# Reordered start-up of the cross-attention block: first layer-norm tiles, their DRAM round trip, and the conversion prologue

A Trainium2 kernel in raw Bass, reviewed for correctness before it was run.

## The reference

~~~python
import numpy as np
import jax
import jax.numpy as jnp
def _softmax(x, axis=-1):
    return jax.nn.softmax(x, axis=axis)
def _gelu(x):
    return jax.nn.gelu(x, approximate=True)
def _silu(x):
    return jax.nn.silu(x)
def _sigmoid(x):
    return jax.nn.sigmoid(x)
def _layernorm(x, axis=-1, eps=1e-05):
    m = jnp.mean(x, axis=axis, keepdims=True)
    v = jnp.var(x, axis=axis, keepdims=True)
    return (x - m) / jnp.sqrt(v + eps)
def _scatter_add(tgt, idx, src, axis=0):
    return tgt.at[idx].add(src)
def _segment_sum(src, seg, n):
    return jax.ops.segment_sum(src, seg, n)
kernel_name = 'mk_decoder_preln_d1_seqx_r8_83e1f4'
def setup_inputs(seed: int=0):
    np.random.seed(seed)
    _w = jnp.asarray
    def _rec_inputs():
        import jax
        import jax.numpy as jnp
        _rk = jax.random.key(seed)
        x = 7.22e-05 + 1 * jax.random.normal(jax.random.fold_in(_rk, 1), (64, 64, 256), jnp.float32)
        _lenS = 64 - jax.random.randint(jax.random.fold_in(_rk, 7), (64,), 0, max(1, 64 // 4) + 1, jnp.int32)
        _lenS2 = 64 - jax.random.randint(jax.random.fold_in(_rk, 8), (64,), 0, max(1, 64 // 4) + 1, jnp.int32)
        _ctx_2048P = jax.random.normal(jax.random.fold_in(_rk, 11), (64, 16, 256), jnp.float32)
        _ctx_2048c = jax.random.dirichlet(jax.random.fold_in(_rk, 511), 0.3 * jnp.ones((16,), jnp.float32), (64, 64))
        _ctx_2048t = jnp.einsum('bsk,bkd->bsd', _ctx_2048c, _ctx_2048P)
        _ctx_2048t = _ctx_2048t * jax.lax.rsqrt(jnp.mean(jnp.square(_ctx_2048t)) + 1e-12) * 0.953939
        ctx_2048 = 4.13588e-05 + 0.999923 * (_ctx_2048t + 0.3 * jax.random.normal(jax.random.fold_in(_rk, 611), (64, 64, 256), jnp.float32))
        return (x, ctx_2048)
    x, ctx_2048 = _rec_inputs()
    def _L0_attn_setup():
        import math
        import jax, jax.numpy as jnp
        import numpy as np
        H = 16
        HKV = 4
        HD = 128
        BASE = 10000.0
        def _rope_tables(L):
            inv_freq = 1.0 / BASE ** (jnp.arange(0, HD, 2, dtype=jnp.float32) / HD)
            pos = jnp.arange(L, dtype=jnp.float32)
            freqs = pos[:, None] * inv_freq[None, :]
            emb = jnp.concatenate([freqs, freqs], axis=-1)
            return (jnp.cos(emb)[None, :, None, :], jnp.sin(emb)[None, :, None, :])
        key = jax.random.key(seed)
        ks = jax.random.split(key, 5)
        B, L, D = (2, 256, 256)
        s = 0.02
        return {'x': jax.random.normal(ks[0], (B, L, D), jnp.float32), 'Wq': jax.random.normal(ks[1], (D, H * HD), jnp.float32) * s, 'Wk': jax.random.normal(ks[2], (D, HKV * HD), jnp.float32) * s, 'Wv': jax.random.normal(ks[3], (D, HKV * HD), jnp.float32) * s, 'Wo': jax.random.normal(ks[4], (H * HD, D), jnp.float32) * s}
    _L0_attn_all = _L0_attn_setup()
    _L0_attn_in = {k: v for k, v in _L0_attn_all.items() if k in ('Wq', 'Wk', 'Wv', 'Wo')}
    del _L0_attn_all
    def _L0_xattn_setup():
        import jax, jax.numpy as jnp
        import numpy as np
        N_HEAD = 8
        key = jax.random.key(seed)
        k1, k2, k3 = jax.random.split(key, 3)
        B, D, L = (4, 128, 256)
        q = jax.random.normal(k1, (B, D, L), dtype=jnp.float32)
        k = jax.random.normal(k2, (B, D, L), dtype=jnp.float32)
        v = jax.random.normal(k3, (B, D, L), dtype=jnp.float32)
        gamma = jnp.ones((), dtype=jnp.float32)
        return {'q': q, 'k': k, 'v': v, 'gamma': gamma}
    _L0_xattn_all = _L0_xattn_setup()
    _L0_xattn_in = {k: v for k, v in _L0_xattn_all.items() if k in ('gamma',)}
    del _L0_xattn_all
    def _L0_ffn_setup():
        import jax, jax.numpy as jnp
        import numpy as np
        E = 8
        TOP_K = 2
        H = 256
        I_MOE = 176
        I_SH = 704
        B, S = (2, 256)
        def _moe_forward(hidden_states, router_weight, gate_up_proj, down_proj, sh_gate_w, sh_up_w, sh_down_w, shared_gate_w):
            b, s, h = hidden_states.shape
            x = hidden_states.reshape(-1, h)
            shared = jnp.einsum('ti,hi->th', jax.nn.silu(x @ sh_gate_w.T) * (x @ sh_up_w.T), sh_down_w)
            logits = x @ router_weight.T
            probs = jax.nn.softmax(logits.astype(jnp.float32), axis=-1)
            top_v, top_i = jax.lax.top_k(probs, TOP_K)
            top_v = top_v / top_v.sum(axis=-1, keepdims=True)
            combine = (jax.nn.one_hot(top_i, E, dtype=top_v.dtype) * top_v[..., None]).sum(axis=1)
            out = jnp.zeros_like(x)
            for e in range(E):
                gu = x @ gate_up_proj[e].T
                gate, up = (gu[:, :I_MOE], gu[:, I_MOE:])
                cur = jax.nn.silu(gate) * up @ down_proj[e].T
                out = out + cur * combine[:, e:e + 1]
            out = out + jax.nn.sigmoid(x @ shared_gate_w.T) * shared
            return out.reshape(b, s, h)
        key = jax.random.key(seed)
        ks = jax.random.split(key, 8)
        scale = 0.02
        return {'hidden_states': jax.random.normal(ks[0], (B, S, H), dtype=jnp.float32), 'router_weight': jax.random.normal(ks[1], (E, H), dtype=jnp.float32) * scale, 'gate_up_proj': jax.random.normal(ks[2], (E, 2 * I_MOE, H), dtype=jnp.float32) * scale, 'down_proj': jax.random.normal(ks[3], (E, H, I_MOE), dtype=jnp.float32) * scale, 'sh_gate_w': jax.random.normal(ks[4], (I_SH, H), dtype=jnp.float32) * scale, 'sh_up_w': jax.random.normal(ks[5], (I_SH, H), dtype=jnp.float32) * scale, 'sh_down_w': jax.random.normal(ks[6], (H, I_SH), dtype=jnp.float32) * scale, 'shared_gate_w': jax.random.normal(ks[7], (1, H), dtype=jnp.float32) * scale}
    _L0_ffn_all = _L0_ffn_setup()
    _L0_ffn_in = {k: v for k, v in _L0_ffn_all.items() if k in ('router_weight', 'gate_up_proj', 'down_proj', 'sh_gate_w', 'sh_up_w', 'sh_down_w', 'shared_gate_w')}
    del _L0_ffn_all
    return {'x': x, 'ctx_2048': ctx_2048, 'L0_attn_Wq': _L0_attn_in['Wq'], 'L0_attn_Wk': _L0_attn_in['Wk'], 'L0_attn_Wv': _L0_attn_in['Wv'], 'L0_attn_Wo': _L0_attn_in['Wo'], 'L0_xattn_gamma': _L0_xattn_in['gamma'], 'L0_ffn_router_weight': _L0_ffn_in['router_weight'], 'L0_ffn_gate_up_proj': _L0_ffn_in['gate_up_proj'], 'L0_ffn_down_proj': _L0_ffn_in['down_proj'], 'L0_ffn_sh_gate_w': _L0_ffn_in['sh_gate_w'], 'L0_ffn_sh_up_w': _L0_ffn_in['sh_up_w'], 'L0_ffn_sh_down_w': _L0_ffn_in['sh_down_w'], 'L0_ffn_shared_gate_w': _L0_ffn_in['shared_gate_w']}
def reference(x, ctx_2048, L0_attn_Wq, L0_attn_Wk, L0_attn_Wv, L0_attn_Wo, L0_xattn_gamma, L0_ffn_router_weight, L0_ffn_gate_up_proj, L0_ffn_down_proj, L0_ffn_sh_gate_w, L0_ffn_sh_up_w, L0_ffn_sh_down_w, L0_ffn_shared_gate_w):
    import jax
    import jax.numpy as jnp
    def _L0_attn_ref(x, Wq, Wk, Wv, Wo):
        import math
        import jax, jax.numpy as jnp
        import numpy as np
        H = 16
        HKV = 4
        HD = 128
        BASE = 10000.0
        def _rope_tables(L):
            inv_freq = 1.0 / BASE ** (jnp.arange(0, HD, 2, dtype=jnp.float32) / HD)
            pos = jnp.arange(L, dtype=jnp.float32)
            freqs = pos[:, None] * inv_freq[None, :]
            emb = jnp.concatenate([freqs, freqs], axis=-1)
            return (jnp.cos(emb)[None, :, None, :], jnp.sin(emb)[None, :, None, :])
        B, L, D = x.shape
        q = (x @ Wq).reshape(B, L, H, HD)
        k = (x @ Wk).reshape(B, L, HKV, HD)
        v = (x @ Wv).reshape(B, L, HKV, HD)
        rep = H // HKV
        k = jnp.repeat(k, rep, axis=2)
        v = jnp.repeat(v, rep, axis=2)
        cos, sin = _rope_tables(L)
        q = q * cos + jnp.roll(q, shift=1, axis=-1) * sin
        k = k * cos + jnp.roll(k, shift=1, axis=-1) * sin
        q = q.transpose(0, 2, 1, 3)
        k = k.transpose(0, 2, 1, 3)
        v = v.transpose(0, 2, 1, 3)
        attn = jnp.einsum('bhqd,bhkd->bhqk', q, k) / math.sqrt(HD)
        attn = jax.nn.softmax(attn, axis=-1)
        out = jnp.einsum('bhqk,bhkd->bhqd', attn, v)
        out = out.transpose(0, 2, 1, 3).reshape(B, L, H * HD)
        return out @ Wo
    def _L0_xattn_ref(q, k, v, gamma):
        import jax, jax.numpy as jnp
        import numpy as np
        N_HEAD = 8
        B, Dq, Lq = q.shape
        Dv, Lk = (v.shape[-2], v.shape[-1])
        h = N_HEAD
        dq = Dq // h
        dv = Dv // h
        qh = q.reshape(B, h, dq, Lq)
        kh = k.reshape(B, h, dq, Lk)
        vh = v.reshape(B, h, dv, Lk)
        scale = 1.0 / jnp.sqrt(jnp.asarray(dq, dtype=q.dtype))
        qk = jnp.einsum('bhdq,bhdl->bhql', qh, kh) * scale
        sm = jax.nn.softmax(qk, axis=-1)
        ret = jnp.einsum('bhql,bhdl->bhdq', sm, vh)
        ret = ret.reshape(B, Dv, Lq)
        return gamma * ret
    def _L0_ffn_ref(hidden_states, router_weight, gate_up_proj, down_proj, sh_gate_w, sh_up_w, sh_down_w, shared_gate_w):
        import jax, jax.numpy as jnp
        import numpy as np
        E = 8
        TOP_K = 2
        H = 256
        I_MOE = 176
        I_SH = 704
        B, S = (2, 256)
        def _moe_forward(hidden_states, router_weight, gate_up_proj, down_proj, sh_gate_w, sh_up_w, sh_down_w, shared_gate_w):
            b, s, h = hidden_states.shape
            x = hidden_states.reshape(-1, h)
            shared = jnp.einsum('ti,hi->th', jax.nn.silu(x @ sh_gate_w.T) * (x @ sh_up_w.T), sh_down_w)
            logits = x @ router_weight.T
            probs = jax.nn.softmax(logits.astype(jnp.float32), axis=-1)
            top_v, top_i = jax.lax.top_k(probs, TOP_K)
            top_v = top_v / top_v.sum(axis=-1, keepdims=True)
            combine = (jax.nn.one_hot(top_i, E, dtype=top_v.dtype) * top_v[..., None]).sum(axis=1)
            out = jnp.zeros_like(x)
            for e in range(E):
                gu = x @ gate_up_proj[e].T
                gate, up = (gu[:, :I_MOE], gu[:, I_MOE:])
                cur = jax.nn.silu(gate) * up @ down_proj[e].T
                out = out + cur * combine[:, e:e + 1]
            out = out + jax.nn.sigmoid(x @ shared_gate_w.T) * shared
            return out.reshape(b, s, h)
        return _moe_forward(hidden_states, router_weight, gate_up_proj, down_proj, sh_gate_w, sh_up_w, sh_down_w, shared_gate_w)
    x = x + _L0_attn_ref(_layernorm(x, axis=-1), L0_attn_Wq, L0_attn_Wk, L0_attn_Wv, L0_attn_Wo)
    x = x + _L0_xattn_ref(_layernorm(x, axis=-1), ctx_2048, ctx_2048, L0_xattn_gamma)
    x = x + _L0_ffn_ref(_layernorm(x, axis=-1), L0_ffn_router_weight, L0_ffn_gate_up_proj, L0_ffn_down_proj, L0_ffn_sh_gate_w, L0_ffn_sh_up_w, L0_ffn_sh_down_w, L0_ffn_shared_gate_w)
    return x
_drawn_inputs = setup_inputs
def setup_inputs(seed=0):
    import zlib
    import numpy as np
    out = dict(_drawn_inputs(seed))
    spreads = {}
    factors = {'L0_attn_Wq': 8.0,
     'L0_attn_Wk': 8.0,
     'L0_ffn_router_weight': 8.0,
     'L0_ffn_gate_up_proj': 7.826,
     'L0_ffn_down_proj': 7.833,
     'L0_ffn_sh_gate_w': 5.606,
     'L0_ffn_sh_up_w': 5.529,
     'L0_ffn_sh_down_w': 5.554,
     'L0_ffn_shared_gate_w': 8.0}
    for name, (base, spread) in spreads.items():
        noise = np.random.default_rng([zlib.crc32(name.encode()), seed]).standard_normal(out[name].shape)
        drawn = base * np.exp(spread * noise) if base else spread * noise
        out[name] = jnp.asarray(drawn.astype(out[name].dtype))
    for name, factor in factors.items():
        out[name] = (out[name] * factor).astype(out[name].dtype)
    return out
~~~

## The kernel before

This version passed the check below.

Parts that the change does not touch are left out, as marked.

~~~python
from contextlib import ExitStack
import numpy as np
import concourse.bass as bass
from concourse import mybir
F32 = mybir.dt.float32
F16 = mybir.dt.float16
ALU = mybir.AluOpType
ACT = mybir.ActivationFunctionType
AX = mybir.AxisListType
P = 128
SEQS, L, D = 64, 64, 256
T = SEQS * L
TILES = T // P
KT = D // P
H, HKV, HD = 16, 4, 128
REP = H // HKV
GT = 4
GN = GT * P
GROUPS = TILES // GT
EPS = 1e-5
S_X, S_W, S_VO = 64.0, 256.0, 2048.0
S_V = 64.0
S_Y, S_C = 16.0, 16.0
S_H, S_CMB = 8.0, 256.0
XH, XD, XJ = 8, 8, 4
XS = XH // XJ
MAXROW = 3 * XD
E, I_MOE, I_SH = 8, 176, 704
MT = -(-(E * I_MOE + I_SH) // P)
HID = MT * P
WC_CHUNKS = 14
CH = 1024
GU_OFF, DN_OFF, RT_OFF = 0, KT * 2 * HID, KT * 2 * HID + MT * D
# ... lines 34 to 47 left out
def ln_rstd(nc, pool, mv, rstd, half, have, count, added, nth, done, setup, scale=1.0, waits=()):
    wait_apart(pool, setup, (have, count), *waits)
    nc.gpsimd.tensor_scalar(rstd[:, :], mv[:, :, 1], EPS, scale ** -2, ALU.add, ALU.mult).then_inc(added, 1)
    pool.wait_ge(added, nth)
    nc.gpsimd.tensor_tensor(rstd[:, :], rstd[:, :], half, ALU.pow).then_inc(done, 1)
def ln_normalise(nc, dve, src, dst, mv, rstd, j, done):
    nc.vector.tensor_scalar(dst, src, mv[:, j, 0:1], rstd[:, j:j + 1], ALU.subtract, ALU.mult).then_inc(done, 1)
# ... lines 55 to 58 left out
def block_a(nc, X, ident, a):
    with ExitStack() as ctx:
        def sb(name, shape, dt=F32):
            return ctx.enter_context(nc.sbuf_tensor(name, shape, dt))
        def sem(name):
            return ctx.enter_context(nc.semaphore(name))
        NCH = 10
        WH = sb("a_wh", [P, NCH, CH], F16)
        WL = sb("a_wl", [P, NCH, CH], F16)
# ... lines 68 to 70 left out
        NST = 4
# ... lines 72 to 83 left out
        V = sb("a_v", [P, 2, GT, HKV * HD])
# ... lines 85 to 90 left out
        B = [ctx.enter_context(nc.psum_tensor(f"a_bank{n}", [P, 512], F32)) for n in range(8)]
# ... lines 92 to 105 left out
        LAST = GROUPS - 1
        SETUP = (v_zero, 3)
# ... lines 108 to 121 left out
        def _(sp):
# ... lines 123 to 127 left out
            for c in range(NCH):
# ... lines 129 to 131 left out
                if c < GROUPS - 1:
                    sp.dma_start(X[:, (c + 1) * GT:(c + 2) * GT, :], xg[c + 1]).then_inc(x_in[c + 1], 16)
        @block.gpsimd
        def _(pool):
            nc.gpsimd.memset(half[:, :], -0.5).then_inc(v_zero, 1)
            for s in range(2):
                pool.wait_ge(v_zero, s + 1)
                nc.gpsimd.memset(V[64 * (1 - s):64 * (1 - s) + 64, s, :, :], 0.0).then_inc(v_zero, 1)
            pool.wait_ge(v_zero, 3)
            ln_rstd(nc, pool, mv, rstd, half[:, :], ln_mv, GT, ln_add, 1, ln_rs, SETUP)
            def body(i, last):
                def rotate_k(j):
                    pool.wait_ge(k_mul, 4 * i + j + 1)
                    if j >= 2:
                        pool.wait_ge(k_tr, 8 * i + 2 * (j - 1))
                    else:
                        pool.wait_ge(k_tr, 8 * i)
                    b = j % 2
                    nc.gpsimd.tensor_tensor(kext[:, b, :, 0:HD], kmul[:, b, 0], kmul[:, b, 1], ALU.add).then_inc(k_wrap, 1)
                    wait_apart(pool, SETUP, (k_wrap, 4 * i + j + 1))
                    nc.gpsimd.tensor_copy(kext[:, b, :, HD:HD + 1], kext[:, b, :, 0:1]).then_inc(k_ext, 1)
                def normalise(kv):
                    for u in range(2):
                        n = 8 * i + 2 * kv + u
                        pool.wait_ge(s_rec, n + 1)
                        if kv >= 1:
                            pool.wait_ge(p_tr, n - 1)
                        else:
                            pool.wait_ge(p_tr, 8 * i)
                        nc.gpsimd.tensor_tensor(pn[:, u].rearrange("p (g k) -> p g k", k=L), pr[:, u].rearrange("p (g k) -> p g k", k=L),
                                                sm[:, u, 2, :].unsqueeze(2).to_broadcast([P, 8, L]), ALU.mult).then_inc(p_ok, 1)
                for j in range(GT):
# ... lines 164 to 172 left out
        def _(act):
            for c in range(NCH):
                act.wait_ge(wa_in[c % NST], 16 * (c // NST + 1))
                scale = S_VO if c == 1 or c >= 6 else S_W
                nc.scalar.activation(WH[:, c], stage[:, c % NST], ACT.Copy, scale=scale).then_inc(w_hi, 1)
                if c == 1:
# ... lines 179 to 181 left out
            def body(i, last):
# ... lines 183 to 194 left out
                def copy_scores(kv):
                    for u in range(2):
                        n = 8 * i + 2 * kv + u
                        act.wait_ge(s_mm, n + 1)
                        if kv >= 1:
                            act.wait_ge(s_tr, n - 1)
                        else:
                            act.wait_ge(s_tr, 8 * i)
                        nc.scalar.activation(st[:, u], B[2 + u][:, :], ACT.Copy).then_inc(s_copy, 1)
# ... lines 204 to 207 left out
                def copy_pT(kv):
                    for u in range(2):
                        n = 8 * i + 2 * kv + u
                        act.wait_ge(p_tr, n + 1)
                        if kv >= 1:
                            act.wait_ge(pv, 2 * (n - 1))
                        else:
                            act.wait_ge(pv, 16 * i)
                        nc.scalar.activation(pT[:, u], B[4 + u][:, :], ACT.Copy).then_inc(p_T, 1)
# ... lines 217 to 227 left out
                for kv in range(HKV):
                    copy_scores(kv)
                    if kv == 0:
                        copy_v(2)
                        exps(0)
                        copy_v(3)
                    else:
                        out_hi(kv - 1, 0)
                        exps(kv)
# ... lines 237 to 244 left out
        def _(dve):
# ... lines 246 to 258 left out
            for c in range(NCH):
                dve.wait_ge(w_hi, c + 1)
                scale = S_VO if c == 1 or c >= 6 else S_W
                nc.vector.scalar_tensor_tensor(WL[:, c], stage[:, c % NST], scale, WH[:, c], ALU.mult, ALU.subtract).then_inc(w_lo, 1)
                if c == 1:
# ... lines 264 to 267 left out
            def body(i, last):
                def multiply_k(j):
                    b = j % 2
                    dve.wait_ge(k_proj, 4 * i + j + 1)
                    if j >= 2:
                        dve.wait_ge(k_wrap, 4 * i + j - 1)
                    else:
                        dve.wait_ge(k_wrap, 4 * i)
                    k = B[j % 2][:, :].rearrange("p (h d) -> p h d", h=HKV)
# ... lines 277 to 282 left out
                def rotate_q(h):
                    kv, r = h // REP, h % REP
                    dve.wait_ge(q_proj, 16 * i + h + 1)
                    if r == 0:
                        if kv >= 2:
                            dve.wait_ge(s_mm, 8 * i + 2 * (kv - 1))
                        else:
                            dve.wait_ge(s_mm, 8 * i)
                    q = B[h % 2][:, :].rearrange("p (b l) -> p b l", l=L)
# ... lines 292 to 295 left out
                def subtract_max(kv):
                    for u in range(2):
# ... lines 298 to 302 left out
                        if kv >= 1:
                            dve.wait_ge(p_ok, n - 1)
                        else:
                            dve.wait_ge(p_ok, 8 * i)
                        nc.vector.tensor_tensor(pr[:, u].rearrange("p (g k) -> p g k", k=L), s,
# ... lines 308 to 353 left out
        def _(pe):
# ... lines 355 to 366 left out
            def body(i, last):
# ... lines 368 to 380 left out
                def transpose_k(j):
                    pe.wait_ge(k_ext, 4 * i + j + 1)
                    if j >= 1:
                        pe.wait_ge(k_T, 8 * i + 2 * j)
                    else:
                        pe.wait_ge(p_T, 8 * i)
                    for b in range(2):
# ... lines 388 to 392 left out
                def project_q(h):
                    if h < 2:
                        pe.wait_ge(k_mul, 4 * i + 3 + h)
                    else:
                        pe.wait_ge(q_rope, 16 * i + h - 1)
                    for kt in range(KT):
                        ins = matmul3(nc, B[h % 2][:, :], w(2 + h // REP, (h % REP) * HD, HD, kt), (xTh[:, kt], xTl[:, kt]), kt == 0, kt == KT - 1)
                    ins.then_inc(q_proj, 1)
                def scores(kv):
                    pe.wait_ge(q_rope, 16 * i + REP * kv + REP)
                    for u in range(2):
                        if kv == 0:
                            pe.wait_ge(k_T, 8 * i + 4 * u + 4)
                        else:
                            pe.wait_ge(s_copy, 8 * i + 2 * kv + u - 1)
                        for pp in range(2):
# ... lines 409 to 415 left out
                def transpose_scores(kv):
                    for u in range(2):
                        n = 8 * i + 2 * kv + u
                        pe.wait_ge(s_copy, n + 1)
                        if kv == 0:
                            pe.wait_ge(k_T, 8 * i + 8)
                        else:
                            pe.wait_ge(p_T, n - 1)
                        for b in range(4):
# ... lines 425 to 432 left out
                def values(kv, half):
                    if kv == 0 and half == 0:
                        pe.wait_ge(v_ok, 4 * i + 4)
                    for p in (2 * half, 2 * half + 1):
                        n = 16 * i + 4 * kv + p
                        pe.wait_ge(p_T, 8 * i + 2 * kv + p // 2 + 1)
                        if 4 * kv + p >= 2:
                            pe.wait_ge(a_lo, n - 1)
                        else:
                            pe.wait_ge(a_lo, 16 * i)
                        for s in range(2):
# ... lines 444 to 446 left out
                def project_out(j, h0, h1):
                    if h0 == 0:
                        if j < 2:
                            pe.wait_ge(q_rope, 16 * i + 15 + j)
                        else:
                            pe.wait_ge(s_copy, 8 * i + 5 + j)
                    for h in range(h0, h1):
# ... lines 454 to 483 left out
                for kv in range(HKV):
# ... lines 485 to 488 left out
                    if kv == 0:
                        project_v(2)
                        project_v(3)
                    else:
                        values(kv - 1, 0)
                    if kv < HKV - 1:
# ... lines 495 to 514 left out
def block_b(nc, X, ident, WCh, WCl, a):
    with ExitStack() as ctx:
        def sb(name, shape, dt=F32):
            return ctx.enter_context(nc.sbuf_tensor("b_" + name, shape, dt))
        def sem(name):
            return ctx.enter_context(nc.semaphore("b_" + name))
        RING = 4
        Q = D
# ... lines 523 to 525 left out
        hm = sb("hm", [P, 2, 2 * Q], F16)
        yst = sb("yst", [P, RING, XS, Q], F16)
        kst = sb("kst", [P, 2, XS * Q], F16)
        kz = sb("kz", [P, RING, XJ, XS * Q], F16)
        vin = sb("vin", [P, 2, 2, 64])
        vst = sb("vst", [P, 2, 2, 2, XH, 32])
        pr = sb("pr", [P, 8, 512])
        mx = sb("mx", [P, 4, 8])
# ... lines 534 to 544 left out
        B = [ctx.enter_context(nc.psum_tensor(f"b_bank{n}", [P, 512], F32)) for n in range(8)]
        cst_in, zeroed, kz_zero, pool_init = sem("cst_in"), sem("zeroed"), sem("kz_zero"), sem("pool_init")
        ln_st, ln_mv, ln_add, ln_rs, y_ok = (sem(n) for n in ("ln_st", "ln_mv", "ln_add", "ln_rs", "y_ok"))
        y_out, y_in, c_in, v_in = sem("y_out"), sem("y_in"), sem("c_in"), sem("v_in")
        hm_y, y_cv, hm_k, k_cv, v_cv = sem("hm_y"), sem("y_cv"), sem("hm_k"), sem("k_cv"), sem("v_cv")
        kz_in = [sem(f"kz_in{n}") for n in range(RING)]
        m_mm, m_red, m_tr, m_row = sem("m_mm"), sem("m_red"), sem("m_tr"), sem("m_row")
        m_in = [sem(f"m_in{n}") for n in range(4)]
# ... lines 553 to 555 left out
        block = ctx.enter_context(nc.Block())
        SETUP = (cst_in, 32)
        PAIRS = TILES
        UN = 8
        ROUNDS = SEQS * XS // UN
        AHEAD = 3
        DMAS_Y, DMAS_K = XJ, XJ
        def in_loop(eng, body):
            body(0, True, 2)
            with eng.Fori(1, ROUNDS - 2) as i:
                body(i, False, 2)
            body(ROUNDS - 2, False, 1)
            body(ROUNDS - 1, False, 0)
        def max_comes(t, first, last):
            return not (first and t == 0) and not (last and t - 1 + AHEAD >= UN)
        def xtile(p):
            return X[:, bass.ds(p, 1), :].rearrange("p o d -> p (o d)")
        y_dram = nc.dram_tensor("y_rows", (2, XJ * XD, 2 * XS, D), F32, kind="Internal").ap()
        @block.sync
        def _(sp):
            def load_ctx(p):
                sp.wait_ge(k_cv, 2 * p)
                sp.dma_start(c32[:, :, :], a["ctxS"][bass.ds(p, 1)].rearrange("o p s q -> (o p) s q")).then_inc(c_in, 16)
            def load_values(p):
                sp.wait_ge(v_cv, p)
                sp.dma_start(vin[:, :, :, :], a["ctxT"][bass.ds(p, 1)].rearrange("o p (t b c) -> (o p) t b c", t=2, b=2)).then_inc(v_in, 16)
            def store_y(p, par):
                in_dram = [] if isinstance(p, int) and p < 2 else [(y_in, 16 * DMAS_Y * (p - 1))]
                wait_apart(sp, SETUP, (y_ok, p + 1), *in_dram)
                sp.dma_start(y_dram[par].rearrange("r s q -> s r q"), y[:, par, :]).then_inc(y_out, 16)
            def stack_y(p, par):
                sp.wait_ge(y_out, 16 * (p + 1))
                sp.wait_ge(y_cv, 2 * p)
                rows = y_dram[par].rearrange("(j d) s q -> j d (s q)", j=XJ)
                for j in range(XJ):
                    three = rows[j].unsqueeze(0).to_broadcast([3, XD, 4 * Q])
                    sp.dma_start(y32[32 * j:32 * j + 3 * XD, :, :].rearrange("p s q -> p (s q)"), three).then_inc(y_in, 16)
            def spread_k(b, r, *waits):
                wait_apart(sp, SETUP, (k_cv, b + 1), *waits)
                for j in range(XJ):
                    rows = slice(32 * j, 32 * j + 32)
                    sp.dma_start(kz[rows, r, j, :], kst[rows, r % 2, :]).then_inc(kz_in[r], 16)
            sp.dma_start(gamma[:, :], a["gamma"].to_broadcast([P, 1])).then_inc(cst_in, 16)
            sp.dma_start(mask[:, :], a["maskB"]).then_inc(cst_in, 16)
            for p in range(2):
                load_ctx(p)
                store_y(p, p)
                if p == 0:
                    sp.wait_ge(zeroed, 1)
                stack_y(p, p)
                if p == 0:
                    sp.wait_ge(kz_zero, 1)
                for q in range(2):
                    spread_k(2 * p + q, 2 * p + q)
                load_values(p)
            load_ctx(2)
            store_y(2, 0)
            def body(i, first, left):
                last = left == 0
                for t in range(UN):
                    s, p, q = UN * i + t, 2 * i + t // 4, t // 4
                    if t % 4 == 0 and not last:
                        stack_y(p + 2, q)
                    if t % 4 == 0 and not (first and t == 0) and not (last and t == 4):
                        load_values(p + 1)
                    if t == 0 and not first and not last:
                        sp.wait_ge(w_lo, i)
                        sp.dma_start(wst[:, :], a["wC"][bass.ds(i - 1, 1)].rearrange("o p n -> (o p) n")).then_inc(w_in, 16)
                    if t % 4 == 3 and left > q:
                        load_ctx(p + 3)
                        store_y(p + 3, 1 - q)
                    if t % 2 == 1 and not last:
                        spread_k(4 * i + (t - 1) // 2 + RING, (t - 1) // 2, (e_mm, 4 * s + 4))
            in_loop(sp, body)
        @block.gpsimd
        def _(pool):
            def convert_y(b, q, r, *waits):
                src = y32[:, 2 * q:2 * q + 2, :].rearrange("p s q -> p (s q)")
                wait_apart(pool, SETUP, (y_in, 8 * DMAS_Y * (b - q + 2)), (y_cv, b), *waits)
                nc.gpsimd.tensor_scalar(hm[:, 0], src, mask[:, 0:1], 1.0, ALU.mult, ALU.mult).then_inc(hm_y, 1)
                pool.wait_ge(hm_y, b + 1)
                nc.gpsimd.tensor_tensor(yst[:, r].rearrange("p s q -> p (s q)"), src, hm[:, 0], ALU.subtract).then_inc(y_cv, 1)
            def convert_k(b, q, *waits):
                src = c32[:, 2 * q:2 * q + 2, :].rearrange("p s q -> p (s q)")
                wait_apart(pool, SETUP, (c_in, 8 * (b - q + 2)))
                nc.gpsimd.tensor_scalar(src, src, S_C, 1.0, ALU.mult, ALU.mult).then_inc(c_sc, 1)
                wait_apart(pool, SETUP, (c_sc, b + 1), (k_cv, b))
                nc.gpsimd.tensor_scalar(hm[:, 1], src, mask[:, 1:2], 1.0, ALU.mult, ALU.mult).then_inc(hm_k, 1)
                pool.wait_ge(hm_k, b + 1)
                for sem, count in waits:
                    pool.wait_ge(sem, count)
                nc.gpsimd.tensor_tensor(kst[:, q, :], src, hm[:, 1], ALU.subtract).then_inc(k_cv, 1)
            def convert_v(p, par, *waits):
                wait_apart(pool, SETUP, (v_in, 16 * (p + 1)), *waits)
                nc.gpsimd.tensor_scalar(vst[:, par].rearrange("p t b h e -> p (t b h) e")[:, :, 0:XD],
                                        vin[:, :, :, :].rearrange("p t b (h d) -> p (t b h) d", d=XD),
                                        1.0, 0.0, ALU.mult, ALU.add).then_inc(v_cv, 1)
            def rstd_of(p):
                ln_rstd(nc, pool, mv, rstd, half[:, :], ln_mv, p + 1, ln_add, p + 1, ln_rs, SETUP, S_Y, [(y_ok, p)])
            nc.gpsimd.memset(half[:, :], -0.5).then_inc(pool_init, 1)
            nc.gpsimd.memset(wst[:, 0:1], 0.0).then_inc(w_lo, 1)
            pool.wait_ge(pool_init, 1)
            pool.wait_ge(cst_in, 32)
            rstd_of(0)
            nc.gpsimd.memset(y32[:, :, :], 0.0).then_inc(zeroed, 1)
            nc.gpsimd.memset(vst[:, :, :, :, :, :], 0.0).then_inc(pool_init, 1)
            for p in range(2):
                if p == 1:
                    rstd_of(1)
                for q in range(2):
                    convert_k(2 * p + q, q, *([(kz_in[q], 16 * DMAS_K)] if p == 1 else []))
                if p == 0:
                    pool.wait_ge(pool_init, 2)
                    nc.gpsimd.memset(vst[:, :, :, :, :, XD:XD + 1].rearrange("p a t b h e -> p (a t b h) e"), 1.0).then_inc(pool_init, 1)
                for q in range(2):
                    convert_y(2 * p + q, q, 2 * p + q)
            rstd_of(2)
            pool.wait_ge(pool_init, 3)
            convert_v(0, 0)
            def body(i, first, left):
                last = left == 0
                for q in range(2):
                    p, s0 = 2 * i + q, UN * i + 4 * q
                    def kst_spread(e):
                        r = 2 * q + 2 + e
                        return kz_in[r % RING], 16 * DMAS_K * (i + r // RING + 1)
                    chunk = bass.ds(i - 1, 1)
                    if not last:
                        convert_k(2 * p + 4, 0, kst_spread(0))
                    if not last:
                        convert_y(2 * p + 4, 0, 2 * q, (e_mm, 4 * (s0 + 2)))
                    if left > q:
                        rstd_of(p + 3)
                    if not last:
                        convert_k(2 * p + 5, 1, kst_spread(1))
                    if not (last and q == 1):
                        convert_v(p + 1, (q + 1) % 2, *([] if first and q == 0 else [(pv, s0)]))
                    if q == 0 and not first and not last:
                        wait_apart(pool, SETUP, (w_in, 16 * i))
                        nc.gpsimd.tensor_scalar(wst[:, :], wst[:, :], S_W, 1.0, ALU.mult, ALU.mult).then_inc(w_sc, 1)
                    if q == 1 and not first and not last:
                        pool.wait_ge(w_hi, i)
                        hi = WCh[:, chunk, :].rearrange("p o n -> p (o n)")
                        nc.gpsimd.tensor_tensor(WCl[:, chunk, :].rearrange("p o n -> p (o n)"), wst[:, :], hi, ALU.subtract).then_inc(w_lo, 1)
                    if not last:
                        convert_y(2 * p + 5, 1, 2 * q + 1, (e_mm, 4 * (s0 + 4)))
            in_loop(pool, body)
        @block.scalar
        def _(act):
            def copy_max(s, t):
                act.wait_ge(m_tr, s + 1)
                if not (isinstance(s, int) and s < 4):
                    act.wait_ge(m_in[t % 4], 4 * (s - t % 4))
                nc.scalar.activation(mrow[:, t % 4, :], B[7][0:XJ, 0:Q], ACT.Copy, scale=-1.0 / (S_Y * S_C)).then_inc(m_row, 1)
            def insert_max(s, t):
                act.wait_ge(m_row, s + 1)
                act.dma_start(yst[MAXROW:P:32, t // 2 % RING, t % 2, :], mrow[:, t % 4, :]).then_inc(m_in[t % 4], 16)
            def copy_numerators(b, par):
                act.wait_ge(pv, 2 * b + 2)
                if not (isinstance(b, int) and b < 2):
                    act.wait_ge(n_tr, b - 1)
                nc.scalar.activation(num[:, par, :], B[6][:, :], ACT.Copy).then_inc(pv_ok, 1)
            for s in range(AHEAD):
                copy_max(s, s)
                insert_max(s, s)
            def body(i, first, left):
                last = left == 0
                for t in range(UN):
                    s = UN * i + t
                    for k in range(XJ):
                        act.wait_ge(e_mm, 4 * s + k + 1)
                        if k == 0 and not (first and t < 2):
                            act.wait_ge(pv, s - 1)
                        nc.scalar.activation(pr[:, 4 * (t % 2) + k, :], B[2 + k][:, :], ACT.Exp,
                                             scale=1.0 / (S_Y * S_C * float(np.sqrt(XD)))).then_inc(e_exp, 1)
                        if k == 0 and max_comes(t, first, last):
                            copy_max(s - 1 + AHEAD, (t - 1 + AHEAD) % UN)
                        if k == 1 and max_comes(t, first, last):
                            insert_max(s - 1 + AHEAD, (t - 1 + AHEAD) % UN)
                    if t % 2 == 0 and not (first and t == 0):
                        copy_numerators(4 * i + t // 2 - 1, (t // 2 - 1) % 2)
                    if t == 5 and not first and not last:
                        act.wait_ge(w_sc, i)
                        nc.scalar.activation(WCh[:, bass.ds(i - 1, 1), :].rearrange("p o n -> p (o n)"), wst[:, :], ACT.Copy).then_inc(w_hi, 1)
            in_loop(act, body)
            copy_numerators(SEQS - 1, 1)
        @block.vector
        def _(dve):
            def statistics(p):
                ln_statistics(nc, dve, [xtile(p)], mv, stats, ln_st, ln_mv, p, SETUP)
            def normalise(p, par):
                dve.wait_ge(ln_rs, p + 1)
                if not (isinstance(p, int) and p < 2):
                    dve.wait_ge(y_out, 16 * (p - 1))
                ln_normalise(nc, dve, xtile(p), y[:, par, :], mv, rstd, 0, y_ok)
            def reduce_max(s, t, k):
                dve.wait_ge(m_mm, 4 * s + k + 1)
                if k == 0 and not (isinstance(s, int) and s < 4):
                    dve.wait_ge(m_tr, s - 3)
                nc.vector.tensor_reduce(out=mx[:, t % 4, k::XJ].unsqueeze(2), in_=B[k % 2][:, :].rearrange("p (t l) -> p t l", t=2),
                                        axis=AX.X, op=ALU.max).then_inc(m_red, 1)
            def divide(b, q, pair):
                dve.wait_ge(n_tr, b + 1)
                v = B[7][:, :].rearrange("p (h t j r) -> p h t j r", h=2, t=2, j=XJ)
                nc.vector.reciprocal(rec[:, :, :, :].unsqueeze(4), v[:, :, :, :, XD:XD + 1]).then_inc(n_rec, 1)
                dve.wait_ge(n_rec, b + 1)
                if q == 0:
                    dve.wait_ge(r_tr, pair)
                for t in range(2):
                    ins = nc.vector.tensor_tensor(ret[:, t, q, :].rearrange("p (h j d) -> p h j d", h=2, j=XJ), v[:, :, t, :, 0:XD],
                                                  rec[:, :, t, :].unsqueeze(3).to_broadcast([P, 2, XJ, XD]), ALU.mult)
                ins.then_inc(r_ok, 1)
            def add_output(p):
                dve.wait_ge(r_tr, p + 1)
                nc.vector.scalar_tensor_tensor(xtile(p), B[7][:, 0:D], gamma[:, 0:1], xtile(p), ALU.mult, ALU.add).then_inc(x_new, 1)
            for p in range(3):
                statistics(p)
                if p == 0:
                    nc.vector.memset(kz[:, :, :, :], 0.0).then_inc(kz_zero, 1)
                normalise(p, p % 2)
            for s in range(AHEAD):
                for k in range(XJ):
                    reduce_max(s, s, k)
            dve.wait_ge(cst_in, 32)
            def body(i, first, left):
                last = left == 0
                for t in range(UN):
                    s = UN * i + t
                    more = not (last and t + AHEAD >= UN)
                    for k in range(XJ):
                        if more:
                            reduce_max(s + AHEAD, (t + AHEAD) % UN, k)
                        if k == 0 and t % 4 == 2 and left > t // 4:
                            statistics(2 * i + t // 4 + 3)
                        if k == 3 and t % 2 == 1 and not (first and t < 3):
                            b = 4 * i + (t - 3) // 2
                            divide(b, ((t - 3) // 2) % 2, 2 * i + (t - 3) // 4)
                        if k == 3 and t % 4 == 2 and not (first and t < 6):
                            add_output(2 * i + (t - 6) // 4)
                    if t % 4 == 3 and left > t // 4:
                        normalise(2 * i + t // 4 + 3, 1 - t // 4)
            in_loop(dve, body)
            divide(SEQS - 1, 1, PAIRS - 1)
            add_output(PAIRS - 1)
        @block.tensor
        def _(pe):
            def maxima_scores(i, t, k):
                r, h, g = t // 2 % RING, t % 2, 4 * (UN * i + t) + k
                if k == 0 and t % 2 == 0:
                    pe.wait_ge(y_cv, 4 * i + t // 2 + 1)
                    pe.wait_ge(kz_in[r], 16 * DMAS_K * (i + t // UN + 1))
                if not (isinstance(g, int) and g < 2):
                    pe.wait_ge(m_red, g - 1)
                for q in range(2):
                    ins = nc.tensor.matmul(B[k % 2][:, q * Q:(q + 1) * Q], yst[:, r, h, q * P:(q + 1) * P],
                                           kz[:, r, k, h * Q:(h + 1) * Q], start=True, stop=True)
                ins.then_inc(m_mm, 1)
            def scores(s, t, k):
                r, h, g = t // 2, t % 2, 4 * s + k
                if k == 0:
                    pe.wait_ge(m_in[t % 4], 4 * (s - t % 4) + 16)
                if not (isinstance(g, int) and g < 4):
                    pe.wait_ge(e_exp, g - 3)
                for l in range(2):
                    ins = nc.tensor.matmul(B[2 + k][:, l * Q:(l + 1) * Q], kz[:, r, k, h * Q + l * P:h * Q + (l + 1) * P],
                                           yst[:, r, h, :], start=True, stop=True)
                ins.then_inc(e_mm, 1)
            def products(i, t):
# ... lines 824 to 829 left out
                for l in range(2):
                    for j in range(XJ):
                        ins = nc.tensor.matmul(B[6][32 * j:32 * j + 32, h * Q:(h + 1) * Q], vst[:, par, l, b, XJ * h + j, :],
                                               pr[:, 4 * (t % 2) + j, l * Q:(l + 1) * Q], start=l == 0, stop=l == 1)
                ins.then_inc(pv, 1)
# ... lines 835 to 857 left out
            def body(i, first, left):
                last = left == 0
                for t in range(UN):
# ... lines 861 to 864 left out
                    for k in range(XJ):
# ... lines 866 to 868 left out
                        if k == 0 and max_comes(t, first, last):
                            if t % 2 == 0 and not (first and t < 4):
                                pe.wait_ge(r_ok, 4 * i + t // 2 - 1)
                            elif t % 4 == 3 and not (first and t < 7):
                                pe.wait_ge(x_new, 2 * i + (t - 7) // 4 + 1)
                            else:
                                pe.wait_ge(m_row, s - 1 + AHEAD)
                            transpose_max(s - 1 + AHEAD, (t - 1 + AHEAD) % UN)
                        if k == 2 and (divides or outputs):
                            if not last or t <= UN - AHEAD:
                                pe.wait_ge(m_row, s + AHEAD)
                            if divides:
                                if last and t > UN - AHEAD:
                                    pe.wait_ge(x_new, 2 * i + 1)
                                transpose_numerators(4 * i + (t - 3) // 2, ((t - 3) // 2) % 2)
                            else:
                                if last and t > UN - AHEAD:
                                    pe.wait_ge(r_ok, 4 * i + 2)
                                transpose_output(2 * i + (t - 6) // 4)
                    if not (first and t == 0):
                        products(i if t else i - 1, (t - 1) % UN)
            in_loop(pe, body)
            products(ROUNDS - 1, UN - 1)
# ... lines 892 to 894 left out
def block_c(nc, X, ident, WCh, WCl, a, out):
    with ExitStack() as ctx:
        def sb(name, shape, dt=F32):
            return ctx.enter_context(nc.sbuf_tensor("c_" + name, shape, dt))
        def sem(name):
            return ctx.enter_context(nc.semaphore("c_" + name))
        NG = E + 1
        LO = 32
# ... lines 903 to 927 left out
        B = [ctx.enter_context(nc.psum_tensor(f"c_bank{n}", [P, 512], F32)) for n in range(8)]
# ... lines 929 to 938 left out
        SETUP = (init, 3)
        LAST = GROUPS - 1
        NR = 9
# ... lines 942 to 951 left out
        def _(sp):
# ... lines 953 to 959 left out
            sp.wait_ge(stored, 16 * GROUPS)
        @block.gpsimd
        def _(pool):
            nc.gpsimd.memset(half[:, :], -0.5).then_inc(init, 1)
            nc.gpsimd.memset(cmb[:, :, :, :], 0.0).then_inc(init, 1)
            nc.gpsimd.memset(cT[:, :], 0.0).then_inc(init, 1)
            pool.wait_ge(init, 3)
            ln_rstd(nc, pool, mv, rstd, half[:, :], ln_mv, GT, ln_add, 1, ln_rs, SETUP)
            def body(i, last):
                for m in range(MT):
                    n = MT * i + m
                    pool.wait_ge(h_hi, n + 1)
                    if m == 0:
                        pool.wait_ge(dn, GT * i)
                    nc.gpsimd.tensor_tensor(hTl[:, m], hs[:, m % 2], hTh[:, m], ALU.subtract).then_inc(h_lo, 1)
                    if m == MT // 2 and not last:
                        used = (z_ok, GT * i + GT)
# ... lines 977 to 1020 left out
        def _(dve):
# ... lines 1022 to 1073 left out
            def body(i, last):
                def hidden(m):
# ... lines 1076 to 1084 left out
                    if m >= 2:
                        dve.wait_ge(h_lo, n - 1)
                    else:
                        dve.wait_ge(h_lo, MT * i)
                    scale = 0.5 / (S_X * S_W) ** 2 * S_H / S_CMB
# ... lines 1090 to 1112 left out
        def _(pe):
# ... lines 1114 to 1137 left out
            def body(i, last):
                def gate_up(m):
                    n = MT * i + m
                    for bank, off, done, read in ((m % 2, 0, g_mm, gs_ok), (2 + m % 2, HID, u_mm, gu_ok)):
                        pe.wait_ge(read, n - 1 if m >= 2 else MT * i)
                        for kt in range(KT):
                            w = wcols(GU_OFF + kt * 2 * HID + off + m * P, P)
                            ins = matmul3(nc, B[bank][:, :], w, (zTh[:, kt], zTl[:, kt]), kt == 0, kt == KT - 1)
                        ins.then_inc(done, 1)
                    if m == 0:
                        pe.wait_ge(cT_lo, i + 1)
                    pe.wait_ge(hs_ok, n - 1 if m >= 2 else MT * i)
                    nc.tensor.matmul(B[4 + m % 2][:, :], sel[:, m * P:(m + 1) * P], cT[:, :], start=True, stop=True).then_inc(c_mm, 1)
                def down(j):
                    pe.wait_ge(x_new, GT * i + j - 1 if j >= 2 else GT * i)
                    for m in range(MT):
                        if j == 0:
# ... lines 1155 to 1176 left out
def build(nc, a, out, phases="ABC"):
    with ExitStack() as ctx:
        X = ctx.enter_context(nc.sbuf_tensor("x_res", [P, TILES, D], F32))
        ident = ctx.enter_context(nc.sbuf_tensor("ident", [P, P], F32))
        block_a(nc, X, ident, a)
        if "B" in phases:
            WCh = ctx.enter_context(nc.sbuf_tensor("wc_hi", [P, WC_CHUNKS, CH], F16))
            WCl = ctx.enter_context(nc.sbuf_tensor("wc_lo", [P, WC_CHUNKS, CH], F16))
# ... lines 1185 to 1187 left out
        else:
            with nc.semaphore("dbg") as dbg, nc.Block() as block:
# ... lines 1190 to 1198 left out
def constants():
# ... lines 1200 to 1203 left out
    tabk = np.concatenate([np.tile(cos * k, (2, 1)), np.tile(sin * k, (2, 1))], axis=1)
    mask = np.zeros((P, 2), np.float32)
    r = np.arange(P) % 32
    mask[:, 0] = np.where((r >= XD) & (r < 2 * XD), 1, 0)
    mask[:, 1] = np.where((r >= 2 * XD) & (r < 3 * XD), 1, 0)
    sel = np.zeros((P, HID), np.float16)
    for n in range(E * I_MOE + I_SH):
        e = min(n // I_MOE, E)
        sel[e, n] = sel[32 + e, n] = 1
    before = np.tile(np.tril(np.ones((E, E), np.float32), -1).reshape(1, E * E), (P, 1))
    return {"maskB": mask, "sel": sel, "before": before, "tabq": tabq.astype(np.float32), "tabk": tabk.astype(np.float32), "ident": np.eye(P, dtype=np.float32)}
def layout(x, ctx_2048, L0_attn_Wq, L0_attn_Wk, L0_attn_Wv, L0_attn_Wo, L0_xattn_gamma, L0_ffn_router_weight,
# ... lines 1216 to 1223 left out
    arr["wA"] = np.stack(chunks)
    c = ctx_2048.reshape(TILES, 2, XS, XJ, XD, D)
    st = np.zeros((TILES, XJ, 32, 2, XS, D), np.float32)
    for n in range(3):
        st[:, :, XD * n:XD * n + XD] = c.transpose(0, 3, 4, 1, 2, 5)
    st[:, :, MAXROW] = S_Y
    arr["ctxS"] = st.reshape(TILES, P, 2 * XS, D)
# ... lines 1231 to 1244 left out
def kernel(**inputs):
# ... lines 1246 to 1249 left out
    aps = {k: nc.dram_tensor("in_" + k, v.shape, mybir.dt.from_np(v.dtype), kind="ExternalInput").ap() for k, v in arrays.items()}
    out = nc.dram_tensor("out", (T, D), F32, kind="ExternalOutput").ap()
# ... lines 1252 to 1255 left out
~~~

## The change

The change shortens the prologue of `block_b`. The first two normalised tiles are stored to DRAM as soon as they exist, and their rstd values are computed back to back on GpSimd. The large `kz` memset moves behind the first two normalisations on VectorE. The key and query conversions are interleaved per ring slot.

~~~diff
--- before.py
+++ after.py
@@ -596,13 +596,16 @@
                     rows = slice(32 * j, 32 * j + 32)
                     sp.dma_start(kz[rows, r, j, :], kst[rows, r % 2, :]).then_inc(kz_in[r], 16)
             sp.dma_start(gamma[:, :], a["gamma"].to_broadcast([P, 1])).then_inc(cst_in, 16)
             sp.dma_start(mask[:, :], a["maskB"]).then_inc(cst_in, 16)
+            load_ctx(0)
+            store_y(0, 0)
+            store_y(1, 1)
             for p in range(2):
-                load_ctx(p)
-                store_y(p, p)
                 if p == 0:
                     sp.wait_ge(zeroed, 1)
+                else:
+                    load_ctx(1)
                 stack_y(p, p)
                 if p == 0:
                     sp.wait_ge(kz_zero, 1)
                 for q in range(2):
@@ -656,23 +659,20 @@
             nc.gpsimd.memset(wst[:, 0:1], 0.0).then_inc(w_lo, 1)
             pool.wait_ge(pool_init, 1)
             pool.wait_ge(cst_in, 32)
             rstd_of(0)
+            rstd_of(1)
             nc.gpsimd.memset(y32[:, :, :], 0.0).then_inc(zeroed, 1)
             nc.gpsimd.memset(vst[:, :, :, :, :, :], 0.0).then_inc(pool_init, 1)
-            for p in range(2):
-                if p == 1:
-                    rstd_of(1)
-                for q in range(2):
-                    convert_k(2 * p + q, q, *([(kz_in[q], 16 * DMAS_K)] if p == 1 else []))
-                if p == 0:
-                    pool.wait_ge(pool_init, 2)
-                    nc.gpsimd.memset(vst[:, :, :, :, :, XD:XD + 1].rearrange("p a t b h e -> p (a t b h) e"), 1.0).then_inc(pool_init, 1)
-                for q in range(2):
-                    convert_y(2 * p + q, q, 2 * p + q)
+            pool.wait_ge(pool_init, 2)
+            nc.gpsimd.memset(vst[:, :, :, :, :, XD:XD + 1].rearrange("p a t b h e -> p (a t b h) e"), 1.0).then_inc(pool_init, 1)
             rstd_of(2)
-            pool.wait_ge(pool_init, 3)
-            convert_v(0, 0)
+            for b in range(RING):
+                convert_k(b, b % 2, *([(kz_in[b - 2], 16 * DMAS_K)] if b >= 2 else []))
+                convert_y(b, b % 2, b)
+                if b == 1:
+                    pool.wait_ge(pool_init, 3)
+                    convert_v(0, 0)
             def body(i, first, left):
                 last = left == 0
                 for q in range(2):
                     p, s0 = 2 * i + q, UN * i + 4 * q
@@ -768,11 +768,11 @@
             def add_output(p):
                 dve.wait_ge(r_tr, p + 1)
                 nc.vector.scalar_tensor_tensor(xtile(p), B[7][:, 0:D], gamma[:, 0:1], xtile(p), ALU.mult, ALU.add).then_inc(x_new, 1)
             for p in range(3):
+                if p == 2:
+                    nc.vector.memset(kz[:, :, :, :], 0.0).then_inc(kz_zero, 1)
                 statistics(p)
-                if p == 0:
-                    nc.vector.memset(kz[:, :, :, :], 0.0).then_inc(kz_zero, 1)
                 normalise(p, p % 2)
             for s in range(AHEAD):
                 for k in range(XJ):
                     reduce_max(s, s, k)
~~~

## The check

The check is the build for the chip, then a run in the instruction-level simulator with its race detector on. The run must end, and the outputs must be finite and agree with the reference within bounds. The ways it can end:

A. it passes
B. a data race: two accesses to the same memory (SBUF, PSUM or DRAM) that nothing orders, a PSUM bank conflict among them
C. a semaphore race: a wait that different increments can meet, or an increment or clear that is not ordered with a wait and can change what the wait sees
D. deadlock or hang: instructions wait on each other for ever, whether the build finds the cycle, the simulator stops, or the run times out
E. NaN or inf turns up in an output or on the way
F. wrong values: finite, but they differ from the reference by more than the check allows
G. a read of memory that was never written or still holds another tile's data, or an access out of bounds
H. the build refuses the kernel: no space, an operand or instruction that the hardware rules do not allow, or a check of the builder such as low-precision accumulation
I. the chip stops the program with an error

## The review, before the run

**Deadlock, traced by engine.**
- GpSimd runs `rstd_of(0)`, then `rstd_of(1)`, which needs `ln_mv` 2 and `y_ok` 1. VectorE reaches both with nothing from SP but the two `cst_in` DMAs, which SP issues first without a wait.
- `zeroed` follows. `rstd_of(2)` needs `ln_mv` 3 and `y_ok` 2. VectorE supplies them after `normalise(1)` and the `kz` memset, neither of which waits on a conversion.
- SP issues `load_ctx(0)`, `store_y(0,0)` and `store_y(1,1)`, waits for `zeroed`, stacks, waits for `kz_zero`, then spreads at `k_cv` 1 and 2.
- `convert_k(1)` sits behind `convert_y(0)`, which needs `y_in` 64. `stack_y(0,0)` is issued before the spreads, so this is satisfied.
- `convert_v(0, 0)` needs `v_in` 16. `load_values(0)` comes after `spread_k(1, 1)` and before `load_ctx(1)`.
- `stack_y(1,1)` needs `y_cv` 2, and `convert_k(2, ...)` needs `c_in` 32 and `kz_in[0]` 64. All are reachable, so no cycle was found.

**Buffers found safe.**
- `mv` and `rstd`: `statistics(p+1)` still follows `normalise(p)`, and `rstd_of(p)` waits for `(y_ok, p)`.
- `kz`: every spread comes after `sp.wait_ge(kz_zero, 1)`.
- `y32`: the memset is ordered by `zeroed`. The second stack waits for `y_cv` 2, so only one batch of `y_in` is in flight.
- `c32`: `load_ctx(1)` waits for `k_cv` 2.
- `kst`: reuse by b = 2 and 3 waits for `kz_in[b - 2]` at 64, the full four DMAs.
- `vst`: zeros, ones and values are ordered by `pool_init` 2 and 3. `vin` is reloaded only after `v_cv` 1.
- `hm`: the two halves are guarded by `y_cv` and `k_cv`.
- PSUM banks, shapes, dtypes and arithmetic are unchanged.

**The doubtful place: `y_out`.** Each `store_y` adds 16 to this single semaphore.

Before the change, SP issued `store_y(1,1)` only after `stack_y(0,0)` had passed `sp.wait_ge(y_out, 16 * (p + 1))`. The first store had therefore landed before the second began. The main loop keeps that shape: `stack_y(p + 2, q)` precedes `store_y(p + 3, 1 - q)`.

Now `store_y(0, 0)` and `store_y(1, 1)` are issued in a row, and nothing between them waits for `y_out`. The second waits for `y_ok` 2, which comes from `normalise(1, 1)`. That function skips its `y_out` wait for p < 2. `ln_rs` 2 comes from `rstd_of(1)`, which does not depend on `y_out` either. No chain orders the first store's completion before the second store's increments.

`y_out` can thus receive up to 32 from two DMAs in flight, while two waits ask for 16:
- `stack_y(0, 0)` on SP reads `y_dram[0]` after `y_out >= 16`.
- `normalise(2, 0)` on VectorE overwrites `y[:, 0]` after `y_out >= 16 * (2 - 1)`.

Both mean "store 0 is complete", but eight engines' increments from each store also make 16. The Trainium skill's "DMA: Bandwidth & Descriptors" says that two in-flight DMAs on one semaphore let the earlier wait pass too soon. It also says that sharing an issuing queue does not give FIFO completion.

Elsewhere the kernel avoids this with `kz_in[r]`, `m_in[t % 4]` and `wa_in[c % NST]`, one semaphore per slot in flight. `cst_in` and each `y_in` batch are waited on only at their full sum.

A detector that judges by ordering should reject the wait even if the simulated timing makes the first store land first. If it instead treats same-queue DMA completions as ordered, the version passes. Values in simulation would probably be right. A data-race report on `y_dram` or `y` is the alternative form of the same fault.

The place that deserves the least trust is the pair `store_y(0, 0)` / `store_y(1, 1)` against the wait for `y_out` at 16.

Chances: A 15%, B 6%, C 74%, D 2%, E 0.5%, F 1%, G 1%, H 0.5%, I 0%.

Forecast: C.

## The result

The version failed with a semaphore race.

~~~text
SemaphoreRace: SP (I-3712) waits for semaphore $159 b_y_out >= 16, which can be met by SP (I-3706) (incremented it to 16) and also by SP (I-3709) (incremented it to 32): on hardware the wait may pass after either.
~~~

## The repair

A later version passed the same check. Against the failing version:

~~~diff
--- before.py
+++ after.py
@@ -593,26 +593,26 @@
             def spread_k(b, r, *waits):
                 wait_apart(sp, SETUP, (k_cv, b + 1), *waits)
                 for j in range(XJ):
                     rows = slice(32 * j, 32 * j + 32)
                     sp.dma_start(kz[rows, r, j, :], kst[rows, r % 2, :]).then_inc(kz_in[r], 16)
             sp.dma_start(gamma[:, :], a["gamma"].to_broadcast([P, 1])).then_inc(cst_in, 16)
             sp.dma_start(mask[:, :], a["maskB"]).then_inc(cst_in, 16)
             load_ctx(0)
             store_y(0, 0)
-            store_y(1, 1)
             for p in range(2):
                 if p == 0:
                     sp.wait_ge(zeroed, 1)
                 else:
                     load_ctx(1)
                 stack_y(p, p)
                 if p == 0:
+                    store_y(1, 1)
                     sp.wait_ge(kz_zero, 1)
                 for q in range(2):
                     spread_k(2 * p + q, 2 * p + q)
                 load_values(p)
             load_ctx(2)
             store_y(2, 0)
             def body(i, first, left):
                 last = left == 0
                 for t in range(UN):
~~~

## Which parts matter

Each of these was run through the same check:

- only the part of the repair at lines 602 to 602 (from `store_y(1, 1)`) of the failing version: deadlocked ("DeadlockException: Deadlock detected! / simulate(): machine quiescent with 8 timeline(s) still parked — deadlock: /   core 0 I-3732: parked on SemWait { wait: SyncWait { sync_type: semaphore, id: 159, ant_name: Some("b_y_out"), wait_mode: sem_ge_imm, wait_value: Some(32), wait_reg: None }, receive_overhead_ns: 0 }")
- only the part of the repair at lines 610 to 610 (from `sp.wait_ge(kz_zero, 1)`) of the failing version: failed with a semaphore race, as before

## Why

**The fault.** In the failing version SP issues these lines in a row:

`store_y(0, 0)`
`store_y(1, 1)`

Each ends in `.then_inc(y_out, 16)`, and both use the one semaphore `y_out`. SP's only waits on it are in `stack_y`: `sp.wait_ge(y_out, 16 * (p + 1))`. The value 16 therefore belongs to `stack_y(0, 0)`.

The message fits this count. I-3706, which took the semaphore to 16, is the first store. I-3709, which took it to 32, is the second. I-3712 is the wait in `stack_y(0, 0)`.

Nothing holds the second store back until the first has landed. `store_y(1, 1)` waits for `y_ok` 2, which comes from `normalise(1, 1)`. That function waits for `ln_rs` 2 and skips its `y_out` wait because `p < 2`. `ln_rs` 2 comes from `rstd_of(1)`, which never looks at `y_out`. So either store's increment may arrive first, and "at least 16" does not mean "store 0 is complete".

The version before the change had the order `store_y(0, 0)`, `stack_y(0, 0)`, `store_y(1, 1)`. SP passed the wait for 16 before it issued the second store.

VectorE has the same exposure. `normalise(2, 0)` waits for `16 * (2 - 1)` before it overwrites `y[:, 0]`. The message does not name this wait, and the evidence does not show whether the detector would have reported it too.

**The repair.** It moves `store_y(1, 1)` to just after `stack_y(p, p)` in the trip with `p == 0`. SP has then already passed `y_out >= 16`, when only store 0 could have raised the count. `store_y(2, 0)` likewise follows the wait for 32 in `stack_y(1, 1)`. Only one store is in flight at a time, so each count names one store. This also covers the wait in `normalise(2, 0)`. It is a cure by ordering; no wait or count was altered to quiet the check.

**The parts.** The two changed lines work only together.
- Deleting the early `store_y(1, 1)` alone deadlocks, parked on `b_y_out` with `wait_value: Some(32)`. In code order `stack_y(1, 1)` comes first on SP and waits for 32. The next store, `store_y(2, 0)`, stands after the loop on the same engine. With store 1 gone, only 16 can ever arrive before that wait.
- Adding the later `store_y(1, 1)` alone leaves the early pair in place and fails with a semaphore race, as before.

The rest of the change stays in the passing version: the moved `kz` memset, the earlier `vst` memset to 1.0, the earlier `rstd_of(1)` and `rstd_of(2)`, the interleaved `convert_k` and `convert_y`, the earlier `convert_v(0, 0)` and the `load_ctx(1)` that now follows `store_y(1, 1)`. None of it causes the failure by itself.

**What is not settled.** The repair gives up the overlap of the first two stores. A separate `y_out` per parity should allow that overlap, with the waits recounted; this is not run. No run shows whether any value came out wrong in the failing version.

## On a chip

It could do harm on a chip: `stack_y(0, 0)` could read `y_dram[0]` before store 0 has landed, and `normalise(2, 0)` could overwrite `y[:, 0]` while store 0 is still reading it. The Trainium skill's "DMA: Bandwidth & Descriptors" reports stale reads on trn2 from two in-flight DMAs on one semaphore, and says that an SP-issued DMA on k engines adds 16 − k at once. If the patterns reach the instruction as written (slowest dims 4 and 128, so k = 4), the two stores add 12 + 12 = 24 without waiting for any data; whether store 0 would in practice still be in flight then depends on timing that no run shows.

## The review in hindsight

The review named the fault, both stores and both exposed waits. The step that decided it was comparing the old and new orders on SP: "The first store had therefore landed before the second began." It then followed `y_ok` 2 back through `normalise(1, 1)` and `rstd_of(1)` and found no `y_out` wait on that path.

One step undersold the danger: "eight engines' increments from each store also make 16". That assumes at least eight engines carry each store. The visible destination pattern is `y_dram[par].rearrange("r s q -> s r q")`, whose slowest dimension is 4. By the rule on the page the review cited, this points to four engines and an immediate 12 from each store, so two issued stores alone would pass the wait.

The hedge that the detector might order completions of one queue kept 15% on a pass. The same page says completion is not FIFO per issuing engine, and the run showed that the detector does not assume it either.

## What to carry to other kernels

When a change hoists a DMA above a wait, list every DMA that can then be in flight on the same semaphore, and check that each wait asks for their full sum, that each has its own semaphore, or that the later DMA is issued only behind a wait that shows the earlier one complete. Look at waits on other engines too, since a threshold that meant "the first one is done" can lose that meaning there as well. When moving such a DMA back, keep it ahead of the first wait that counts on its increment: removing the early store without placing it later deadlocked here.
